# A change to a kernel

A Trainium2 kernel in Tile. Each change is traced through the code before it is run; then its result is given, and at the end why.

## The kernel

This version passes the check below. Parts that the changes do not touch are left out, as marked.

~~~python
from contextlib import ExitStack
import concourse.bass as bass
import concourse.tile as tile
from concourse import mybir
from concourse.masks import make_identity
from concourse._compat import with_exitstack
F32 = mybir.dt.float32
BF16 = mybir.dt.bfloat16
F16 = mybir.dt.float16
AF = mybir.ActivationFunctionType
ALU = mybir.AluOpType
PSUM = bass.MemoryType.PSUM
P = 128
GC = 2
GT = GC * P
D = 512
KD = D // P
E = 1024
KE = E // P
FF = 2048
KF = FF // P
TAPS = 4
HIST = TAPS - 1
A_MIN = -200.0
A_SCALE = 2.0**-40
A_LOG_MAX = 88.0
A_ROUND = 1.5 * 2.0**15
LO_SCALE = 2.0**10
LOG_TERMS = [0.24393907, 0.21398561, 0.28620207, 0.3999871, 0.6666668, 2.0]
MASKED = -(2.0**15)
class Mixer:
    def __init__(self, name, heads, state, c_at, mup_z, mup_conv, eps, norm_after_gate):
        self.name = name
        self.heads = heads
        self.head = E // heads
        self.state = state
# ... lines 37 to 41 left out
        self.tiles = self.conv // P
# ... lines 43 to 46 left out
        self.cols = self.dt0 + heads
        self.c_tile, self.c_part = c_at
MIX_A = Mixer("a", 16, 64, (KE, 64), 1.0, 1.0, 1e-6, True)
MIX_B = Mixer("b", 64, 128, (KE + 1, 0), 0.25, 0.5, 1e-5, False)
# ... lines 51 to 88 left out
):
    nc = tc.nc
    NB, S, _ = x.shape
    NCH = S // P
    NT = NB * NCH
    const = ctx.enter_context(tc.tile_pool(name="const", bufs=1))
    xp = ctx.enter_context(tc.tile_pool(name="xp", bufs=6, reuse_waits="tile"))
    dr = ctx.enter_context(tc.tile_pool(name="dr", bufs=1, space=bass.MemoryType.DRAM))
    wts = ctx.enter_context(tc.tile_pool(name="wts", bufs=1))
    pp = ctx.enter_context(tc.tile_pool(name="pp", bufs=2, reuse_waits="tile"))
# ... lines 99 to 101 left out
    for part in ("a", "f", "b"):
        streams.append([dr.tile([P, D], F32, tag=f"x{part}{i}", name=f"x{part}{i}") for i in range(NT)])
    streams.append([out_rows[i] for i in range(NT)])
    def load_x(src, i, name):
        t = xp.tile([P, D], F32, tag="x", name=name)
        nc.sync.dma_start(t, src[i])
        return t
    def load_big(tag, shape, src, name, parts):
        t = wts.tile(shape, F32, tag=tag, name=name)
        v = src.rearrange("(k p) n -> p k n", p=P)
        for i, (k0, k1, n0, n1) in enumerate(parts):
            eng = nc.sync if i % 2 == 0 else nc.gpsimd
            eng.dma_start(t[:, k0:k1, n0:n1], v[:, k0:k1, n0:n1])
        return t
    first_x = [load_x(x_rows, i, f"x_first{i}") for i in range(GC)]
    ident = const.tile([P, P], F32, tag="ident", name="ident")
    make_identity(nc, ident)
    ones = const.tile([P, P], F32, tag="ones", name="ones")
    nc.vector.memset(ones, 1.0)
    le = const.tile([P, P], F32, tag="le", name="le")
# ... lines 122 to 124 left out
    gt = const.tile([P, P], F32, tag="gt", name="gt")
# ... lines 126 to 128 left out
    later = const.tile([P, P], BF16, tag="later", name="later")
    nc.vector.tensor_scalar(later, le, 1.0, -MASKED, ALU.subtract, ALU.mult)
    ident16 = const.tile([P, P], BF16, tag="ident16", name="ident16")
    nc.vector.tensor_copy(ident16, ident)
    neg_half = const.tile([P, 1], F32, tag="neg_half", name="neg_half")
    nc.vector.memset(neg_half, -0.5)
    cols = const.tile([P, 4 * KD + KF], F32, tag="cols", name="cols")
    ing, inb, png, pnb = (cols[:, n * KD : (n + 1) * KD] for n in range(4))
    d1b = cols[:, 4 * KD :]
    gam, bet = (pp.tile([P, D], F32, tag=tag, name=tag, bufs=1) for tag in ("gam", "bet"))
    def rsqrt(v):
        nc.gpsimd.tensor_tensor(v, v, neg_half[: v.shape[0]], ALU.pow)
    def layer_stats(pool, src, eps, tag, name, out=None):
        n = src.shape[0]
        st = pool.tile([P, 6], F32, tag=f"st_{tag}", name=f"st_{name}")
        nc.vector.bn_stats(st[:n], src)
        mv = pool.tile([P, 2], F32, tag=f"mv_{tag}", name=f"mv_{name}") if out is None else out
        nc.vector.bn_aggr(mv[:n], st[:n])
        nc.vector.tensor_scalar_add(mv[:n, 1:2], mv[:n, 1:2], eps)
        rsqrt(mv[:n, 1:2])
        return mv[:n]
    def normalize(dst, src, mv):
        nc.vector.tensor_scalar(dst, src, mv[:, 0:1], mv[:, 1:2], ALU.subtract, ALU.mult)
    def load_shared():
        for t, v in ((ing, in_gamma), (inb, in_beta), (png, pn_gamma), (pnb, pn_beta), (d1b, d1_b)):
            nc.gpsimd.dma_start(t, v)
        for t, v in ((gam, out_gamma), (bet, out_beta)):
            nc.gpsimd.dma_start(t, v.partition_broadcast(P))
    def mixer(m, in_w, conv_w, conv_b, dt_bias, A_log, Dv, norm_w, out_w, src, dst, first, stats, last_steps={}):
        NH, HD, N = m.heads, m.head, m.state
        HB = 4
        HT = P // HD
        HALF = NH // 2
        CT = max(HD, 32)
        CG = P // CT
        HC = CT // HD
        HW = 2 * HC - 1
        TS = NH // 16
        HP = max(NH, 32)
        LB = 4
        SH = P // N
        SW = E // SH
        NE = 2 * NH + NH // SH
        def state_at(half):
            return (slice(half * N, half * N + N), slice(0, 512)) if SH == 2 else (slice(0, N), slice(half * 512, half * 512 + 512))
        stack = ExitStack()
        with stack:
            wk = stack.enter_context(tc.tile_pool(name=f"wk_{m.name}", bufs=1, reuse_waits="tile"))
            sm = stack.enter_context(tc.tile_pool(name=f"sm_{m.name}", bufs=2, reuse_waits="tile"))
            p_mm = stack.enter_context(tc.tile_pool(name=f"mm_{m.name}", bufs=7, space=PSUM))
            p_y = stack.enter_context(tc.tile_pool(name=f"y_{m.name}", bufs=1, space=PSUM))
            dram = stack.enter_context(tc.tile_pool(name=f"cs_{m.name}", bufs=2, space=bass.MemoryType.DRAM))
            def mm(name):
                return p_mm.tile([P, 512], F32, tag="mm", name=name)
            cuts = [(m.z0, 256), (m.bc0, m.cols), (m.h0, m.h0 + 512), (m.h0 + 512, m.bc0), (256, m.h0)]
            w_in = load_big(
                "w1", [P, KD, m.cols], in_w, f"w_in_{m.name}", [(0, KD, n0, n1) for n0, n1 in cuts]
            )
            q = nc.scalar if first else nc.sync
            Ab = wk.tile([P, NH], F32, tag="Ab", name=f"Ab_{m.name}")
            q.dma_start(Ab, A_log.partition_broadcast(P))
            cw = wk.tile([P, m.tiles, TAPS], F32, tag="cw", name=f"cw_{m.name}")
            q.dma_start(cw, conv_w)
            cb = wk.tile([P, m.tiles], F32, tag="cb", name=f"cb_{m.name}")
            q.dma_start(cb, conv_b)
            dtb = wk.tile([P, NH], F32, tag="dtb", name=f"dtb_{m.name}")
            q.dma_start(dtb, dt_bias.partition_broadcast(P))
            nw = wk.tile([P, KE], F32, tag="nw", name=f"nw_{m.name}")
            nc.sync.dma_start(nw, norm_w)
            Dc = wk.tile([P, KE], F32, tag="Dc", name=f"Dc_{m.name}")
# ... lines 199 to 213 left out
            hdts = [
                wk.tile([P, NH // HC, HW, HD], F32, tag=f"hdt{i}", name=f"hdt_{m.name}_{i}") for i in range(2)
# ... lines 216 to 220 left out
            flags = wk.tile([P, 2 * HB + 3], F32, tag="flags", name=f"flags_{m.name}")
# ... lines 222 to 235 left out
            for i in range(2):
                past = wk.tile([P, TS, P], F16, tag=f"past{i}", name=f"past_{m.name}_{i}")
# ... lines 238 to 241 left out
                upto = wk.tile([P, TS, HB, P], F16, tag=f"upto{i}", name=f"upto_{m.name}_{i}")
# ... lines 243 to 254 left out
            sign = wk.tile([P, 1], F32, tag="sign", name=f"sign_{m.name}")
# ... lines 256 to 259 left out
            def catch_up():
                while later_on:
                    later_on.pop(0)()
            small = []
            def large(*args, **kw):
                nc.tensor.matmul(*args, **kw)
                if small:
                    small.pop(0)()
            def finish(part):
                while any(p is part for p, _ in pending):
                    small.pop(0)()
            pending = []
            def defer(part, steps, first=False):
                runs = []
                for n, step in enumerate(steps):
                    last = n == len(steps) - 1
                    if last:
                        pending.append((part, None))
                    def run(step=step, last=last):
                        step()
                        if last:
                            pending[:] = [p for p in pending if p[0] is not part]
                    runs.append(run)
                small[:] = runs + small if first else small + runs
            class Group:
                def __init__(self, b, g):
                    self.b, self.g = b, g
                    self.tag = f"{m.name}_{b}_{g}"
                    self.xs = []
                    self.early = {}
                    for c in range(GC):
                        i = b * NCH + g * GC + c
                        self.xs.append(first[i] if i < len(first) else load_x(src, i, f"x_{self.tag}_{c}"))
                    tiles = [b * NCH + g * GC + c for c in range(GC)]
                    self.steps = [last_steps[i](i, x) for i, x in zip(tiles, self.xs) if i in last_steps]
            def norm(f, prev):
                tag = f.tag
                mv = sm.tile([P, GC, 3], F32, tag="mv_x", name=f"mv_{tag}")
                def measure(c):
                    st = sm.tile([P, 6], F32, tag="st_x", name=f"st_{tag}_{c}")
                    nc.vector.bn_stats(st, f.xs[c])
                    nc.vector.bn_aggr(mv[:, c, 0:2], st)
                    nc.vector.tensor_scalar_add(mv[:, c, 1:2], mv[:, c, 1:2], 1e-5)
                    rsqrt(mv[:, c, 1:2])
# ... lines 304 to 317 left out
                for c in range(GC):
                    nc.vector.scalar_tensor_tensor(mv[:, c, 2:3], mv[:, c, 0:1], -1.0, mv[:, c, 1:2], ALU.mult, ALU.mult)
                    xn = wk.tile([P, D], F32, tag="xn", name=f"xn_{tag}_{c}", bufs=2)
# ... lines 321 to 326 left out
                xnT = f.xnT = wk.tile([P, KD, HIST + GT], F32, tag="xnT", name=f"xnT_{tag}", bufs=3)
# ... lines 328 to 331 left out
                def turn(c, k, tps={}):
                    if k == 0:
                        tps[c] = mm(f"tpx_{tag}_{c}")
                    nc.tensor.transpose(tps[c][:, k * P : (k + 1) * P], xns[c][:, k * P : (k + 1) * P], ident)
                    if k == KD - 1:
                        nc.scalar.copy(
                            xnT[:, :, HIST + c * P : HIST + (c + 1) * P], tps[c].rearrange("p (k t) -> p k t", k=KD)
                        )
                defer(xnT, [lambda c=c, k=k: turn(c, k) for c in range(GC) for k in range(KD)])
                yield
            def front(f, behind):
# ... lines 343 to 345 left out
                f.Bc = wk.tile([N, GT], F32, tag="Bc", name=f"Bc_{tag}", bufs=2)
                f.Cc = wk.tile([P, GT], F32, tag="Cc", name=f"Cc_{tag}", bufs=2)
                f.hs = []
                us = {}
                def convolve(j):
# ... lines 351 to 359 left out
                    u = us[j] = wk.tile([P, GT], F32, tag="u", name=f"u_{tag}_{j}", bufs=3)
# ... lines 361 to 367 left out
                def silu(j):
                    u = us.pop(j)
                    th = wk.tile([P, GT], F32, tag="th", name=f"th_{tag}_{j}", bufs=2)
# ... lines 371 to 381 left out
                    if j % 2 == 0:
                        f.hs.append(wk.tile([P, 2, GT], F32, tag="h", name=f"h_{tag}_{j}", bufs=8))
                    nc.vector.scalar_tensor_tensor(f.hs[-1][:, j % 2, :], th, 1.0, u, ALU.add, ALU.mult)
                v = sm.tile([P, GC, NH], F32, tag="v", name=f"v_{tag}", bufs=1)
                pds = []
                def project_dt(c, k):
                    if k == 0:
                        pds.append(mm(f"pd_{tag}_{c}"))
                    nc.tensor.matmul(
                        pds[c][:, :NH],
                        xnT[:, k, HIST + c * P : HIST + (c + 1) * P],
                        w_in[:, k, m.dt0 : m.dt0 + NH],
                        start=(k == 0),
                        stop=(k == KD - 1),
                    )
                    if k == KD - 1:
                        nc.vector.tensor_add(v[:, c, :], pds[c][:, :NH], dtb)
# ... lines 399 to 401 left out
                def gate(n):
# ... lines 403 to 415 left out
                    if q == 1:
                        tz = wk.tile([P, 512], F32, tag="t2k", name=f"tz_{tag}_{rr}", bufs=4)
                        nc.scalar.activation(tz, pz, AF.Tanh, scale=gc)
                        later_on.append(lambda: gated(pz, tz))
                def gated(pz, tz):
                    z = wk.tile([P, 2, GT], F32, tag="z", name=f"z_{tag}_{len(f.zs)}", bufs=7)
                    nc.vector.scalar_tensor_tensor(z.rearrange("p e t -> p (e t)"), tz, 1.0, pz, ALU.add, ALU.mult)
                    f.zs.append(z)
                def softplus():
                    finish(v)
                    dt = f.dt = sm.tile([P, GC, NH], F32, tag="dt", name=f"dt_{tag}")
# ... lines 427 to 429 left out
                    exu = wk.tile([P, 512], F32, tag="t2k", name=f"exu_{tag}", bufs=4)
# ... lines 431 to 446 left out
                    a = f.a = sm.tile([P, GC, NH], F32, tag="a", name=f"a_{tag}")
                    nc.vector.tensor_mul(a, dt, Ab.unsqueeze(1).to_broadcast([P, GC, NH]))
                    nc.vector.tensor_scalar(a, a, A_MIN * A_SCALE, 1.0 / A_SCALE, ALU.max, ALU.mult)
                    parts = wk.tile([P, 512], F32, tag="t2k", name=f"parts_{tag}", bufs=4)
# ... lines 451 to 459 left out
                    for c in range(GC):
                        nc.tensor.matmul(
                            pcs[: 2 * HP, c * P : (c + 1) * P],
                            parts[:, c, :, :].rearrange("p i h -> p (i h)"),
                            le,
                            start=True,
                            stop=True,
                        )
                    rows = slice(0, 2 * HP)
                    ncs = wk.tile([P, 512], F32, tag="t2k", name=f"ncs_{tag}", bufs=4)
                    two = wk.tile([P, 2, GT], F16, tag="two", name=f"two_{tag}")
                    nc.scalar.activation(ncs[rows, :GT], pcs[rows, :GT], AF.Identity, scale=sign[rows])
                    nc.scalar.activation(two[rows, 0], pcs[rows, :GT], AF.Identity, scale=sign[rows])
                    nc.vector.tensor_sub(two[rows, 1], ncs[rows, :GT], two[rows, 0])
                    f.cs = dram.tile([GC, 2 * HP // 4, 2, 4, P], F16, tag="cs", name=f"csd_{tag}")
                    for c in range(GC):
                        for j in range(2):
                            nc.sync.dma_start(f.cs[c, :, j], two[rows, j, c * P : (c + 1) * P])
                    yield
                order = [*range(KE, m.tiles), *range(KE)]
                steps = [("gate", n) for n in range(2)] + [("conv", n) for n in range(3)]
                steps += [("gate", n) for n in (2, 3)] + [("conv", n) for n in range(3, len(order))]
                steps += [("gate", n) for n in range(4, 8)]
                more = norm(behind, f if behind.b == f.b else None) if behind is not None else iter(())
                soft = softplus()
                for at, (kind, n) in enumerate(steps):
# ... lines 486 to 500 left out
                yield 0.0
            def heads_of(ap):
                return ap.rearrange("p (h d) -> p h d", d=HD)
            def over_head(ap, parts, n):
                return ap.unsqueeze(2).to_broadcast([parts, n, HD])
            def packed(t, n):
                return t[:, n, 0::2, :]
            def lay_sums(f, c):
                k = f.b * NCH + f.g * GC + c
                past, upto = pasts[k % 2], sums[k % 2]
                upto = upto.rearrange("(r w) t h l -> r w t h l", w=32)
                for i in range(2):
                    rows = f.cs[c, i * HP // 4 : (i * HP + NH) // 4].rearrange("(t r) j h l -> t r j h l", r=4)
                    for j in range(2):
                        nc.sync.dma_start(upto[:, 10 * i + j], rows[:, :, j].rearrange("t r h l -> r t h l"))
                    for r in range(4):
                        p0 = 32 * r + 10 * i + 2
                        nc.sync.dma_start(past[p0 : p0 + 2 * HB], rows[:, r].rearrange("t j h l -> (j h) t l"))
            state = {"S": None, "tail": iter(())}
            def tail(f, c, sqs):
                i = f.b * NCH + f.g * GC + c
                tag = f"{m.name}_{i}"
                cols = slice(c * P, (c + 1) * P)
                pout = mm(f"pout_{tag}")
                ssq = mm(f"ssq_{tag}")
                for e in range(KE):
                    on = dict(start=(e == 0), stop=(e == KE - 1))
                    nc.tensor.matmul(pout, f.hs[e // 2][:, e % 2, cols], w_out[:, e, :], **on)
                    if e >= KE - 2:
                        nc.tensor.matmul(
                            ssq[:, 0:1], sqs[0][:, e - KE + 2, :], ones[:, 0:1], start=(e == KE - 2), stop=(e == KE - 1)
                        )
                po = wk.tile([P, D], F32, tag="t2k", name=f"out_{tag}", bufs=4)
                rs = sm.tile([P, 1], F32, tag="rs", name=f"rs_{tag}", bufs=1)
                def leave():
                    nc.scalar.copy(po, pout)
                    nc.vector.tensor_scalar(rs, ssq[:, 0:1], 1.0 / E, m.eps, ALU.mult, ALU.add)
                    rsqrt(rs)
                later_on.append(leave)
                yield
                nc.vector.tensor_scalar_mul(rs, rs, gc)
                nc.vector.scalar_tensor_tensor(f.xs[c], po, rs, f.xs[c], ALU.mult, ALU.add)
                later_on.append(lambda: nc.scalar.dma_start(dst[i], f.xs[c]))
                layer_stats(sm, f.xs[c], 1e-5, "g", f"g{tag}", out=stats[:, i, 0:2])
                later_on.append(
                    lambda: nc.vector.scalar_tensor_tensor(
                        stats[:, i, 2:3], stats[:, i, 0:1], -1.0, stats[:, i, 1:2], ALU.mult, ALU.mult
                    )
                )
                yield
            def prologue(f, c):
                i = f.b * NCH + f.g * GC + c
                tag = f"{m.name}_{i}"
                cols = slice(c * P, (c + 1) * P)
                hdt = hdts[i % 2]
                got = {}
                def turn(half, q):
                    if q == 0:
                        got["tp"] = mm(f"tph_{tag}_{half}")
                    tp = got["tp"]
                    nc.tensor.transpose(tp[:, q * P : (q + 1) * P], f.hs[half * 2 + q // 2][:, q % 2, cols], ident)
                    if q < 3:
                        return
                    n = slice(half * HALF // HC, (half + 1) * HALF // HC)
                    nc.vector.tensor_mul(
                        packed(hdt, n),
                        tp.rearrange("p (n u d) -> p n u d", u=HC, d=HD),
                        f.dt[:, c, half * HALF : (half + 1) * HALF]
                        .rearrange("p (n u) -> p n u", u=HC)
                        .unsqueeze(3)
                        .to_broadcast([P, HALF // HC, HC, HD]),
                    )
                    later_on.append(lambda: skip(half))
                def skip(half):
                    for e in range(4 * half, 4 * half + 4):
                        h = f.hs[e // 2][:, e % 2, cols]
                        nc.scalar.activation(h, h, AF.Identity, scale=Dc[:, e : e + 1])
                def sums_of(q):
                    if q == 0:
                        got["misc"] = mm(f"misc_{tag}")
                    misc = got["misc"]
                    if q == 0:
                        nc.tensor.matmul(misc[:, :P], f.Bc[:, cols], f.Cc[:N, cols], start=True, stop=True)
                    elif q < 3:
                        nc.tensor.matmul(
                            misc[:, P + (q - 1) * NH : P + q * NH], (le, gt)[q - 1], f.a[:, c, :], start=True, stop=True
                        )
                    elif q == 3:
                        for i in range(SH):
                            nc.tensor.matmul(
                                misc[i * N : i * N + N, P + 2 * NH : P + NE],
                                ones[:, :N],
                                f.a[:, c, i * NH // SH : (i + 1) * NH // SH],
                                start=True,
                                stop=True,
                                skip_group_check=True,
                            )
                    else:
                        nc.tensor.transpose(misc[:, P + NE : P + NE + N], f.Bc[:, cols], ident[:N, :N])
                        Gm = wk.tile([P, P], F32, tag="Gm", name=f"Gm_{tag}", bufs=2)
                        nc.vector.tensor_mul(Gm, misc[:, :P], le)
                        ea = sm.tile([P, NE], F32, tag="ea", name=f"ea_{tag}", bufs=2)
                        nc.scalar.activation(ea, misc[:, P : P + NE], AF.Exp)
                        Bt = wk.tile([P, N], F32, tag="Bt", name=f"Bt_{tag}", bufs=2)
                        nc.scalar.copy(Bt, misc[:, P + NE : P + NE + N])
                        f.early[c] = Gm, ea, Bt
                return [lambda q=q: sums_of(q) for q in range(5)] + [
                    lambda half=half, q=q: turn(half, q) for half in range(2) for q in range(4)
                ]
            def chunk(f, c, following):
                ci = f.g * GC + c
                i = f.b * NCH + ci
                tag = f"{m.name}_{i}"
                cols = slice(c * P, (c + 1) * P)
                begin, end = ci == 0, ci == NCH - 1
                hs, zs, a, Bc, Cc = f.hs, f.zs, f.a, f.Bc, f.Cc
                past, upto = pasts[i % 2], sums[i % 2]
                last = state["tail"]
                hdt = hdts[i % 2]
                finish(f)
                Gm, ea, Bt = f.early[c]
                el, er, et = ea[:, :NH], ea[:, NH : 2 * NH], ea[:, 2 * NH :]
                if c + 1 < GC:
                    defer(f, prologue(f, c + 1))
                def decays(t):
                    sg = [mm(f"seg_{tag}_{t}_{r}").rearrange("p (h l) -> p h l", h=HB) for r in range(4)]
                    for r in range(4):
                        for q in range(2):
                            at = slice(64 * q, 64 * q + 64)
                            nc.tensor.matmul(
                                sg[r][at, :, at],
                                ident16[at, at],
                                later[at, at].unsqueeze(1).to_broadcast([64, HB, 64]),
                                start=True,
                                stop=False,
                                skip_group_check=True,
                            )
                    for r in range(4):
                        rows = slice(32 * r, 32 * r + 21)
                        nc.tensor.matmul(
                            sg[r], past[rows, t, :], upto[rows, t], start=False, stop=True, skip_group_check=True
                        )
                    Ls = []
                    for r0 in (0, 2):
                        L = wk.tile([P, 2, HB, P], F32, tag="L", name=f"L_{tag}_{t}_{r0}", bufs=LB)
                        for r in range(2):
                            nc.scalar.activation(L[:, r], sg[r0 + r], AF.Exp)
                        Ls.append(L)
                    return Ls
                def weigh(Ls):
                    for L in Ls:
                        Lr = L.rearrange("p r h l -> p (r h) l")
                        nc.vector.tensor_mul(Lr, Lr, Gm.unsqueeze(1).to_broadcast([P, 2 * HB, P]))
                def inner(t, Ls, half, py, started):
                    for n in range(2 * HB):
                        if CG == 4:
                            u, cg = divmod(n, CG)
                            e, r, hq = 2 * t + half, cg // 2, cg % 2 * 2 + u
                        else:
                            r, hq = divmod(n, HB)
                            e, cg, u = 4 * half + 2 * r + hq // 2, hq % 2, 0
                        h = e * HT + cg * HC + u
                        nc.tensor.matmul(
                            py[cg * CT : (cg + 1) * CT, e % 4, :],
                            hdt[:, h // HC, u : u + HC, :],
                            Ls[half][:, r, hq, :],
                            start=not started[cg],
                            stop=False,
                            skip_group_check=True,
                        )
                        started[cg] = True
                tmps = []
                def from_state():
                    pos = []
                    for half in range(2):
                        rows, hsl = state_at(half)
                        po = mm(f"po_{tag}_{half}")
                        nc.tensor.matmul(po, Cc[rows, cols], state["S"][rows, hsl], start=True, stop=True)
                        pos.append(po)
                    for half, po in enumerate(pos):
                        tmp = wk.tile([P, 512], F32, tag="yo", name=f"yo_{tag}_{half}", bufs=2)
                        nc.vector.tensor_mul(
                            heads_of(tmp), heads_of(po), over_head(el[:, half * HALF : (half + 1) * HALF], P, HALF)
                        )
                        tmps.append(tmp)
                def open_y(half):
                    py = p_y.tile([P, 4, P], F32, tag="y", name=f"py_{tag}_{half}")
                    if not begin:
                        for q in range(4):
                            nc.tensor.matmul(
                                py[:, q, :],
                                tmps[half][:, q * P : (q + 1) * P],
                                ident,
                                start=(q == 0),
                                stop=False,
                                is_transpose=True,
                                skip_group_check=True,
                            )
                    return py, [not begin] * CG
                sqs = []
                def close_y(half, py):
                    sq = wk.tile([P, 4, P], F32, tag="sq", name=f"sq_{tag}_{half}", bufs=2)
                    for r in range(2):
                        yh = hs[half * 2 + r][:, :, cols]
                        nc.vector.tensor_add(yh, py[:, 2 * r : 2 * r + 2, :], yh)
                        sr = sq[:, 2 * r : 2 * r + 2, :]
                        if not m.norm_after_gate:
                            nc.scalar.activation(sr, yh, AF.Square)
                        nc.gpsimd.tensor_mul(yh, yh, zs[half * 2 + r][:, :, cols])
                        if m.norm_after_gate:
                            later_on.append(
                                lambda sr=sr, yh=yh: nc.scalar.activation(sr, yh, AF.Square, scale=gc)
                            )
                    sqs.append(sq)
                def to_state():
                    if end:
                        state["S"] = None
                        return
                    for q in range(2 // SH):
                        pst = mm(f"pst_{tag}_{q}")
                        for half in range(q, q + SH):
                            rows, hsl = state_at(half)
                            nc.tensor.matmul(
                                pst[rows],
                                Bt,
                                hdr[:, half * 512 : half * 512 + 512],
                                start=True,
                                stop=True,
                                skip_group_check=True,
                            )
                        if begin:
                            nc.vector.tensor_copy(Sp[:, hsl], pst)
                        else:
                            nc.vector.tensor_add(Sp[:, hsl], Sp[:, hsl], pst)
                    state["S"] = Sp
                state.pop("fold", lambda: None)()
# ... lines 737 to 740 left out
                if not end:
                    hdr = wk.tile([P, E], F32, tag="hdr", name=f"hdr_{tag}")
                    nc.gpsimd.tensor_mul(
                        hdr.rearrange("p (n u d) -> p n u d", u=HC, d=HD),
                        packed(hdt, slice(0, NH // HC)),
                        er.rearrange("p (n u) -> p n u", u=HC).unsqueeze(3).to_broadcast([P, NH // HC, HC, HD]),
                    )
                    if begin:
                        Sp = wk.tile([P, SW], F32, tag="S", name=f"S_{tag}")
                    else:
                        Sp = state["S"]
                        nc.gpsimd.tensor_mul(heads_of(Sp), heads_of(Sp), over_head(et, P, NH // SH))
                yield 2.0
                weigh(L0)
                if CG == 4:
                    L1 = decays(1)
                    next(last, None)
                    yield 2.2
                    weigh(L1)
                    py, on = open_y(0)
                    for half in range(2):
                        inner(0, L0, half, py, on)
# ... lines 763 to 777 left out
                    for half in range(2):
                        inner(3, L3, half, py, on)
                    close_y(1, py)
                else:
                    next(last, None)
# ... lines 783 to 785 left out
                    for half in range(2):
                        py, on = open_y(half)
                        inner(0, L0, half, py, on)
                        close_y(half, py)
                        yield 3.8
                if following is not None:
                    lay_sums(*following)
                def fold():
                    nc.vector.tensor_add(sqs[0], sqs[0], sqs[1])
                    nc.vector.tensor_add(sqs[0][:, :2], sqs[0][:, :2], sqs[0][:, 2:])
# ... lines 796 to 837 left out
    def ffn(r, src, dst, stats, filling, bias_on_pe):
        CG = P // 32
        KQ = KF // CG
        leaves = r == 0
        stack = ExitStack()
        with stack:
            wk = stack.enter_context(tc.tile_pool(name=f"wk_f{r}", bufs=1, reuse_waits="tile"))
            sm = stack.enter_context(tc.tile_pool(name=f"sm_f{r}", bufs=4, reuse_waits="tile"))
            p_tp = stack.enter_context(tc.tile_pool(name=f"tp_f{r}", bufs=2, space=PSUM))
            p_g = stack.enter_context(tc.tile_pool(name=f"g_f{r}", bufs=2, space=PSUM))
            p_t = stack.enter_context(tc.tile_pool(name=f"t_f{r}", bufs=2, space=PSUM))
            p_c = stack.enter_context(tc.tile_pool(name=f"c_f{r}", bufs=2, space=PSUM))
            def load_tile(i, name):
                t = wk.tile([P, D], F32, tag="x", name=name, bufs=10)
                nc.sync.dma_start(t, src[i])
                return t
            def row(src, tag, parts=P):
                t = wk.tile([parts, D], F32, tag=tag, name=f"{tag}_{r}")
                nc.gpsimd.dma_start(t, src.partition_broadcast(parts))
                return t
            gw = wk.tile([P, KD, D], F32, tag="gw", name=f"gw_{r}")
# ... lines 859 to 861 left out
            w_d1 = wts.tile([P, KD, FF], F32, tag="w1", name=f"d1_{r}")
            xl = wk.tile([NB, D], F32, tag="row", name=f"xl_{r}")
            w_agg = wk.tile([P, KD, D], F32, tag="aggbc", name=f"agg_{r}")
            d2_rows = d2_w.rearrange("(s r) n -> s r n", s=2)
            w_d2 = [wts.tile([P, KE, D], F32, tag="w2", name=f"d2a_{r}")]
            w_d2.append(wk.tile([P, KE, D], F32, tag="d2b_w", name=f"d2b_w_{r}"))
            v_d1 = d1_w.rearrange("(k p) n -> p k n", p=P)
            ahead = {}
            with tc.manual_schedule(engines={mybir.EngineType.SP}):
# ... lines 871 to 879 left out
                for w, v in zip(w_d2, d2_rows):
                    nc.sync.dma_start(w, v.rearrange("(k p) n -> p k n", p=P))
            def spread(ap):
                return ap.unsqueeze(2).to_broadcast([P, ap.shape[1], NB])
            def zero_columns(tag, n):
                t = wk.tile([P, n, 32], F32, tag=tag, name=f"{tag}_{r}")
                nc.gpsimd.memset(t, 0.0)
                return t
            tnT = zero_columns("tnT", KD)
            hT = zero_columns("hT", KF)
            sums = wk.tile([P, NB], F32, tag="sums", name=f"sums_{r}")
# ... lines 891 to 893 left out
            def to_columns(src, n, name):
                tp = p_c.tile([P, 512], F32, tag="c", name=name)
                for k in range(n):
                    nc.tensor.transpose(
                        tp[:, k * NB : (k + 1) * NB], src[:, k * P : (k + 1) * P], ident[:NB, :NB]
                    )
                return tp[:, : n * NB].rearrange("p (k b) -> p k b", k=n)
            def bank(name):
                return p_t.tile([P, D], F32, tag="t", name=name)
            def split_project(src, weight, name):
# ... lines 904 to 915 left out
                rows = wk.tile([P, D], F32, tag="rows", name=f"rows_{name}", bufs=2)
# ... lines 917 to 925 left out
            th = wk.tile([NB, D], F32, tag="thought", name=f"thought_{r}")
# ... lines 927 to 929 left out
            for s in range(4):
                tag = f"{r}_{s}"
                tn = wk.tile([NB, D], F32, tag="row", name=f"tn_{tag}")
# ... lines 933 to 945 left out
                hr = wk.tile([P, D], F32, tag="rows", name=f"hr_{tag}", bufs=2)
                nc.scalar.copy(hr, ps)
                tp = p_c.tile([P, 512], F32, tag="c", name=f"tph_{tag}")
# ... lines 949 to 959 left out
            def normed(i, xi, name):
                xn = wk.tile([P, D], F32, tag="xn", name=name, bufs=6)
                nc.scalar.activation(xn, xi, AF.Identity, bias=stats[:, i, 2:3], scale=stats[:, i, 1:2])
                return xn
            def turn_tile(i, xn):
                tag = f"{r}_{i}"
                tp = p_tp.tile([P, 512], F32, tag="tp", name=f"tpg_{tag}")
                for k in range(KD):
                    nc.tensor.transpose(tp[:, k * P : (k + 1) * P], xn[:, k * P : (k + 1) * P], ident)
                xnT = wk.tile([P, KD, P], F32, tag="xnT", name=f"xnT_f{tag}", bufs=2)
                nc.scalar.copy(xnT.rearrange("p k t -> p (k t)"), tp)
                return xnT
            def project_gate(i, xnT):
                tag = f"{r}_{i}"
                ps = p_g.tile([P, 512], F32, tag="g", name=f"g_ps_{tag}")
                for k in range(KD):
                    nc.tensor.matmul(ps, xnT[:, k, :], gw[:, k, :], start=(k == 0), stop=(k == KD - 1 and not bias_on_pe))
                if bias_on_pe:
                    nc.tensor.matmul(ps, ones[0:1, :], gb[0:1, :], start=False, stop=True)
                return ps
            kept = {}
            for i in filling:
# ... lines 982 to 984 left out
                if leaves:
                    nc.vector.tensor_add(ps, ps, gb)
                    sg = wk.tile([P, D], F32, tag="sg", name=f"sg_{tag}", bufs=4)
                    nc.scalar.activation(sg, ps, AF.Tanh, scale=0.5)
                    kept[i] = dr.tile([P, D], F32, tag=f"sg{i}", name=f"sgd_{tag}")
                    nc.sync.dma_start(kept[i], sg)
                else:
                    kept[i] = wk.tile([P, D], F32, tag="kept", name=f"kept_{tag}", bufs=len(filling))
                    nc.vector.tensor_copy(kept[i], ps)
            w_bc = wk.tile([P, KD, D], F32, tag="aggbc", name=f"bc_{r}")
            nc.sync.dma_start(w_bc, bc_w.rearrange("(k p) n -> p k n", p=P))
            nc.vector.tensor_scalar_mul(bcb, bcb, 0.5)
            thT = wk.tile([P, KD, NB], F32, tag="thT", name=f"thT_{r}")
# ... lines 998 to 1001 left out
            hb = wk.tile([NB, D], F32, tag="row", name=f"hb_{r}")
            nc.vector.scalar_tensor_tensor(hb, ps[:NB], 0.5, bcb, ALU.mult, ALU.add)
            hbd = dr.tile([NB, D], F32, tag="hb", name=f"hbd_{r}")
            nc.sync.dma_start(hbd, hb)
            hbc = {}
            def halves(b):
                if b not in hbc:
                    pool, n = (pp, 2) if leaves else (wk, NB)
                    hbc[b] = pool.tile([P, D], F32, tag="hbc", name=f"hbc_{r}_{b}", bufs=n)
                    nc.sync.dma_start(hbc[b], hbd[b].partition_broadcast(P))
                return hbc[b]
            class Tile:
                def __init__(self, i, resumed):
                    self.i, self.resumed = i, resumed
                    self.tag = f"{r}_{i}"
                    self.x = load_tile(i, f"x_{'g' if resumed else 'f'}{self.tag}")
                def normalize(self):
                    self.xn = normed(self.i, self.x, f"xn_{'g' if self.resumed else 'f'}{self.tag}")
                def turn(self):
                    if not self.resumed:
                        self.xnT = turn_tile(self.i, self.xn)
                def project(self):
                    if not self.resumed:
                        self.th = project_gate(self.i, self.xnT)
                def add_bias(self):
                    if not self.resumed and not bias_on_pe:
                        nc.vector.tensor_add(self.th, self.th, gb)
                def tanh(self):
                    if self.resumed:
                        self.th = p_c.tile([P, D], F32, tag="c", name=f"th_{self.tag}")
                        nc.scalar.activation(self.th, kept[self.i], AF.Tanh, scale=0.5)
                    else:
                        nc.scalar.activation(self.th, self.th, AF.Tanh, scale=0.5)
                def weigh(self):
                    self.sg = wk.tile([P, D], F32, tag="sg", name=f"sc_{self.tag}", bufs=4)
                    nc.vector.scalar_tensor_tensor(
                        self.sg, self.th, 1.0, halves(self.i // NCH), ALU.add, ALU.mult
                    )
                def add(self):
                    nc.gpsimd.tensor_add(self.sg, self.xn, self.sg)
                def add_beta(self):
                    nc.gpsimd.tensor_add(self.x, self.x, bet)
                def measure(self):
                    self.mo = sm.tile([P, 3], F32, tag="mo", name=f"mo_{self.tag}")
                    layer_stats(sm, self.sg, 1e-6, "o", f"o{self.tag}", out=self.mo[:, 0:2])
                def shift(self):
                    mo = self.mo
                    nc.vector.scalar_tensor_tensor(mo[:, 2:3], mo[:, 0:1], -1.0, mo[:, 1:2], ALU.mult, ALU.mult)
                def scale(self):
                    self.no = bank(f"no_{self.tag}")
                    nc.scalar.activation(
                        self.no, self.sg, AF.Identity, bias=self.mo[:, 2:3], scale=self.mo[:, 1:2]
                    )
                def leave(self):
                    nc.vector.tensor_mul(self.no, self.no, gam)
                    nc.vector.tensor_add(self.x, self.no, self.x)
                    nc.sync.dma_start(dst[self.i], self.x)
# ... lines 1059 to 1094 left out
            def last_step(i, xi):
                tag = f"{r}_{i}"
                hb_i = halves(i // NCH)
                sg = pp.tile([P, D], F32, tag="sgl", name=f"sgl_{tag}")
                nc.sync.dma_start(sg, kept[i])
                def steps():
                    nc.vector.scalar_tensor_tensor(sg, sg, 1.0, hb_i, ALU.add, ALU.mult)
                    o = pp.tile([P, D], F32, tag="o", name=f"o_{tag}", bufs=1)
# ... lines 1103 to 1114 left out
    stats = [pp.tile([P, NT, 3], F32, tag="stats", name=f"stats_{r}") for r in range(2)]
# ... lines 1116 to 1121 left out
def _columns(v):
    return v.reshape(-1, P).T
def _taps(w):
    return w.reshape(-1, P, TAPS).transpose(1, 0, 2)
_A, _B, _F = "L0_attn_a_", "L0_attn_b_", "L0_ffn_"
_INS = [
# ... lines 1128 to 1161 left out
def kernel(**inputs):
# ... lines 1163 to 1167 left out
    for name, lay in _INS:
# ... lines 1169 to 1171 left out
        args.append(nc.dram_tensor(f"in_{name}", a.shape, mybir.dt.from_np(a.dtype), kind="ExternalInput").ap())
    shape = inputs[_A + "x"].shape
    args.append(nc.dram_tensor("out_0", shape, F32, kind="ExternalOutput").ap())
# ... lines 1175 to 1179 left out
~~~

## The check

Each version is built for the chip and then run in the instruction-level simulator with its race detector on. The run must end, and the outputs must be finite and agree with the reference within bounds. A version can fail by a data race, a semaphore race, a deadlock, NaN or inf, wrong values, a read of memory that it has not written, or a refusal by the build. The simulator fills memory that was never written with NaN and refuses most reads of bytes that still belong to an earlier tile. Tile gives a tile its slot at its first write; tiles of one tag take their slots in the order in which the code first writes them, while other ready work may be reordered; a deadlock over slots is found when the kernel is built.

## Change 1, to the kernel above

~~~diff
--- before.py
+++ after.py
@@ -168,9 +168,11 @@
         LB = 4
         SH = P // N
         SW = E // SH
-        NE = 2 * NH + NH // SH
-        def state_at(half):
-            return (slice(half * N, half * N + N), slice(0, 512)) if SH == 2 else (slice(0, N), slice(half * 512, half * 512 + 512))
+        NL = NH if SH == 1 else 0
+        NE = NL + NH + NH // SH
+        def of_half(ap, i):
+            w = ap.shape[-1] // KE
+            return ap.rearrange("p (q i w) -> p i q w", i=SH, w=w)[:, i]
         stack = ExitStack()
         with stack:
             wk = stack.enter_context(tc.tile_pool(name=f"wk_{m.name}", bufs=1, reuse_waits="tile"))
@@ -287,6 +289,7 @@
                     self.tag = f"{m.name}_{b}_{g}"
                     self.xs = []
                     self.early = {}
+                    self.els_at = {}
                     for c in range(GC):
                         i = b * NCH + g * GC + c
                         self.xs.append(first[i] if i < len(first) else load_x(src, i, f"x_{self.tag}_{c}"))
@@ -471,6 +474,15 @@
                     nc.scalar.activation(ncs[rows, :GT], pcs[rows, :GT], AF.Identity, scale=sign[rows])
                     nc.scalar.activation(two[rows, 0], pcs[rows, :GT], AF.Identity, scale=sign[rows])
                     nc.vector.tensor_sub(two[rows, 1], ncs[rows, :GT], two[rows, 0])
+                    if SH == 2:
+                        pel = mm(f"pel_{tag}")
+                        for c in range(GC):
+                            nc.tensor.matmul(pel[:NH, c * P : (c + 1) * P], a[:, c, :], le, start=True, stop=True)
+                        elh = wk.tile([NH, GT], F32, tag="elh", name=f"elh_{tag}")
+                        nc.scalar.activation(elh, pel[:NH, :GT], AF.Exp)
+                        f.els = dram.tile([GC, NH, P], F32, tag="els", name=f"els_{tag}")
+                        for c in range(GC):
+                            nc.sync.dma_start(f.els[c], elh[:, c * P : (c + 1) * P])
                     f.cs = dram.tile([GC, 2 * HP // 4, 2, 4, P], F16, tag="cs", name=f"csd_{tag}")
                     for c in range(GC):
                         for j in range(2):
@@ -516,6 +528,14 @@
                     for r in range(4):
                         p0 = 32 * r + 10 * i + 2
                         nc.sync.dma_start(past[p0 : p0 + 2 * HB], rows[:, r].rearrange("t j h l -> (j h) t l"))
+                if SH == 2 and f.g * GC + c > 0:
+                    el = f.els_at[c] = wk.tile([P, NH // 2, P], F32, tag="elb", name=f"elb_{m.name}_{k}", bufs=2)
+                    rows = f.els[c].rearrange("(q i u) l -> i q (u l)", i=SH, u=HT)
+                    for i in range(SH):
+                        nc.sync.dma_start(
+                            el[i * N : i * N + N].rearrange("p (q u) l -> p q (u l)", u=HT),
+                            rows[i].unsqueeze(0).to_broadcast([N, KE // SH, HT * P]),
+                        )
             state = {"S": None, "tail": iter(())}
             def tail(f, c, sqs):
                 i = f.b * NCH + f.g * GC + c
@@ -581,16 +601,17 @@
                     misc = got["misc"]
                     if q == 0:
                         nc.tensor.matmul(misc[:, :P], f.Bc[:, cols], f.Cc[:N, cols], start=True, stop=True)
-                    elif q < 3:
-                        nc.tensor.matmul(
-                            misc[:, P + (q - 1) * NH : P + q * NH], (le, gt)[q - 1], f.a[:, c, :], start=True, stop=True
-                        )
+                    elif q == 1:
+                        if NL:
+                            nc.tensor.matmul(misc[:, P : P + NL], le, f.a[:, c, :], start=True, stop=True)
+                    elif q == 2:
+                        nc.tensor.matmul(misc[:, P + NL : P + NL + NH], gt, f.a[:, c, :], start=True, stop=True)
                     elif q == 3:
                         for i in range(SH):
                             nc.tensor.matmul(
-                                misc[i * N : i * N + N, P + 2 * NH : P + NE],
+                                misc[i * N : i * N + N, P + NL + NH : P + NE],
                                 ones[:, :N],
-                                f.a[:, c, i * NH // SH : (i + 1) * NH // SH],
+                                of_half(f.a[:, c, :], i),
                                 start=True,
                                 stop=True,
                                 skip_group_check=True,
@@ -619,7 +640,7 @@
                 hdt = hdts[i % 2]
                 finish(f)
                 Gm, ea, Bt = f.early[c]
-                el, er, et = ea[:, :NH], ea[:, NH : 2 * NH], ea[:, 2 * NH :]
+                el, er, et = ea[:, :NL], ea[:, NL : NL + NH], ea[:, NL + NH :]
                 if c + 1 < GC:
                     defer(f, prologue(f, c + 1))
                 def decays(t):
@@ -671,11 +692,18 @@
                         started[cg] = True
                 tmps = []
                 def from_state():
+                    if SH == 2:
+                        Cs = wk.tile([P, NH // 2, P], F32, tag="Cs", name=f"Cs_{tag}")
+                        spread = Cc[:, cols].unsqueeze(1).to_broadcast([P, NH // 2, P])
+                        nc.vector.tensor_mul(Cs, f.els_at[c], spread)
+                        tmps[:] = [Cs, state["S"]]
+                        return
                     pos = []
                     for half in range(2):
-                        rows, hsl = state_at(half)
                         po = mm(f"po_{tag}_{half}")
-                        nc.tensor.matmul(po, Cc[rows, cols], state["S"][rows, hsl], start=True, stop=True)
+                        nc.tensor.matmul(
+                            po, Cc[:, cols], state["S"][:, half * 512 : half * 512 + 512], start=True, stop=True
+                        )
                         pos.append(po)
                     for half, po in enumerate(pos):
                         tmp = wk.tile([P, 512], F32, tag="yo", name=f"yo_{tag}_{half}", bufs=2)
@@ -685,6 +713,22 @@
                         tmps.append(tmp)
                 def open_y(half):
                     py = p_y.tile([P, 4, P], F32, tag="y", name=f"py_{tag}_{half}")
+                    if SH == 2 and not begin:
+                        Cs, S = tmps
+                        on = [False] * CG
+                        for q in range(2):
+                            for i, cg in ((0, 0), (1, 1), (0, 1), (1, 0)):
+                                j = (2 * half + q) * HT + cg
+                                nc.tensor.matmul(
+                                    py[cg * CT : (cg + 1) * CT, 2 * q + i, :],
+                                    S[i * N : i * N + N, j * HD : (j + 1) * HD],
+                                    Cs[i * N : i * N + N, j, :],
+                                    start=not on[cg],
+                                    stop=False,
+                                    skip_group_check=True,
+                                )
+                                on[cg] = True
+                        return py, on
                     if not begin:
                         for q in range(4):
                             nc.tensor.matmul(
@@ -718,12 +762,12 @@
                         return
                     for q in range(2 // SH):
                         pst = mm(f"pst_{tag}_{q}")
-                        for half in range(q, q + SH):
-                            rows, hsl = state_at(half)
+                        hsl = slice(q * 512, q * 512 + 512)
+                        for i in range(SH):
                             nc.tensor.matmul(
-                                pst[rows],
+                                pst[i * N : i * N + N],
                                 Bt,
-                                hdr[:, half * 512 : half * 512 + 512],
+                                of_half(hdr, i) if SH == 2 else hdr[:, hsl],
                                 start=True,
                                 stop=True,
                                 skip_group_check=True,
@@ -745,11 +789,11 @@
                         packed(hdt, slice(0, NH // HC)),
                         er.rearrange("p (n u) -> p n u", u=HC).unsqueeze(3).to_broadcast([P, NH // HC, HC, HD]),
                     )
-                    if begin:
-                        Sp = wk.tile([P, SW], F32, tag="S", name=f"S_{tag}")
-                    else:
-                        Sp = state["S"]
-                        nc.gpsimd.tensor_mul(heads_of(Sp), heads_of(Sp), over_head(et, P, NH // SH))
+                    Sp = state["S"]
+                    if begin or SH == 2:
+                        Sp = wk.tile([P, SW], F32, tag="S", name=f"S_{tag}", bufs=SH)
+                    if not begin:
+                        nc.gpsimd.tensor_mul(heads_of(Sp), heads_of(state["S"]), over_head(et, P, NH // SH))
                 yield 2.0
                 weigh(L0)
                 if CG == 4:
~~~

### Trace

1. Hunks in order.
- `NL`, `NE`, `of_half` replace `state_at`. Mixer a: NH=16, HD=64, N=64, SH=2, SW=512, HT=2, CT=64, CG=2, HC=1, NL=0, NE=24. Mixer b: NH=64, HD=16, N=128, SH=1, CG=4, NL=64, NE=192 as before.
- `els_at` dict added on `Group`.
- `softplus`: new PSUM tile `pel` (tag "mm"), SBUF `elh` [16,256], DRAM `els` [2,16,128] with bufs=2.
- `lay_sums`: new SBUF `elb` [128,8,128] with bufs=2, filled by two broadcast DMAs.
- `sums_of`: column offsets in `misc` move, and q==3 uses `of_half`.
- `chunk`: the slices `el, er, et` move.
- `from_state`: for SH==2 a new `Cs` [128,8,128] with bufs=1; for SH==1 the slices are written out.
- `open_y`: for SH==2, eight matmuls into `py` from `S` and `Cs` on partition halves.
- `to_state`: `of_half(hdr, i)` into `pst[i*N : i*N+N]`.
- `Sp`: a fresh tile each chunk for SH==2, tag "S" with bufs=SH.

2. Mixer b. Does it change? `misc[:, P : P+64]`, `[P+64 : P+128]` and `[P+128 : P+192]` equal the old offsets. `of_half` with i=1 in the rearrange has w=8, q=8 and covers all 64 columns in order. `po` reads `Cc[:, cols]` and `S[:, half*512:...]`, equal to the old slice(0,128). `Sp` has bufs=1 at `begin` and is otherwise `state["S"]` scaled in place. Mixer b computes the same values.

3. New state layout for a. `of_half(hdr, i)`: w=1024/8=128, q=4, so it picks E-tiles e=2q+i. Column block j=2q+u of partition half i holds head (2q+i)*2+u. For `et`, `of_half(f.a[:, c, :], i)` has w=2, q=4, giving head 4q+2i+u, which is the same head. Its output `misc[i*64 : i*64+64, 128+16 : 128+24]` is 8 columns. `ea` holds er at 0:16 and et at 16:24; the transpose goes to columns 152:216. The empty slice `ea[:, :0]` is formed but never used for SH==2. The layouts agree.

4. `elh` and `elb`. The matmul takes `a[:, c, :]` as stationary [128,16] and `le` as moving, so `pel[h, l]` = sum over s of a[s,h]·le[s,l]. The old `el` was le^T·a, the same cumulative sum transposed. `pel[:16, 0:128]` and `[128:256]` are single start/stop matmuls, so the second clears only bits, and the Exp reads only written columns. `"(q i u) l -> i q (u l)"` gives head 4q+2i+u, and `el` index (q u)=j matches step 3. Both DMAs together write all 128 partitions. The source repeats while the destination does not, which is allowed.

5. Who writes `els_at[c]` before `from_state` reads it? `lay_sums(*following)` runs in the previous chunk, under `f.g * GC + c > 0`, which is `not begin`. It already reads `f.cs`, which is traced after the `els` writes with no `yield` between them, so `f.els` exists. The call sites of `from_state` and `to_state` (lines 737-740, 763-777, 783-785) are left out. With bufs=2, `elb` for chunk k+1 is written while chunk k's copy was consumed earlier by `tensor_mul(Cs, ...)`. No slot cycle forms.

6. `Cs` reads `Cc[:, cols]` on all 128 partitions. The old `from_state` read `Cc[rows, cols]` with rows 0:64 and 64:128 for a, so both halves are written and hold C. Both SBUF inputs start at partition 0. `Cs` has bufs=1; its readers are `open_y(0)` and `open_y(1)` of the same chunk, traced before the next chunk's write.

7. `S` slots. Chunk 0 writes slot 0 by `tensor_copy(Sp[:, hsl], pst)` with hsl=0:512. Chunk 1 writes slot 1 by the GpSimd scale, reading slot 0. `open_y` of chunk 1 reads slot 0 through `tmps`, which `from_state` fills from `state["S"]`. Chunk 2 takes slot 0 after chunk 1's `open_y(1)`. The `end` chunk allocates nothing. Two slots suffice.

8. Index check in `open_y`. half=0, q=0: j=cg, slot 2q+i=i, so e=i and the head is 2e+cg. By step 3, half i with j=2q'+u holds head 4q'+2i+u; with q'=0, u=cg this is 2i+cg, a match. half=1, q=1: q'=3, head 12+2i+cg, and e=4+2+i gives 12+2i+cg, a match. In `inner`, `e % 4` and `cg` address the same places.

9. Written-bits. `py` is [128,4,128] fp32, 2 KiB per partition, one bank. Order for q=0:
- (0,0): start, partitions 0:64, slot 0.
- (1,1): start, partitions 64:128, slot 1.
- (0,1): partitions 64:128, slot 0, bits clear, overwrite.
- (1,0): partitions 0:64, slot 1, overwrite.

For q=1 slots 2 and 3 have clear bits and are overwritten. The two starts clear different quadrants, so neither loses the other's data. `on` returns [True, True] and `inner` accumulates. The arithmetic is right.

10. Row tiles. Operands `S[i*64 : i*64+64]` and `Cs[i*64 : ...]` put i=0 on array rows 0:64 and i=1 on rows 64:128, which are two row tiles. The Trainium skill, "PSUM — Partial Sum Buffer", states that different row tiles cannot access one bank at the same time and that software must synchronise them. It reports measured collisions when two row tiles write one bank × quadrant. Its summary offers the bank, or at least the quadrant, as the guard. Is any such pair unordered here? Adjacent pairs are:
- (0,0)→(1,1): different rows, different quadrants.
- (1,1)→(0,1): rows 64:128 then rows 0:64, both writing partitions 64:128 of the `py` bank.
- (0,1)→(1,0): different rows, different quadrants.
- (1,0) of q=0 → (0,0) of q=1: different rows, both writing partitions 0:64.

The second and fourth pairs share bank and quadrants from different row tiles, back to back, 128 columns each.

11. Does anything order those pairs? They write different slots (1 versus 0, 1 versus 2), so no data dependency joins them. Tile gives two TensorE instructions queue order only. The Trainium skill, "TensorE: Matmul & The Clock Gate", states that matmuls start and end in program order but that those on different row groups run concurrently, a few ns apart. Program order therefore does not separate the writes. `skip_group_check=True` adds no wait. The old `from_state` gave each row half its own tile `po_{tag}_{half}`, hence its own bank, and that separation goes with the removed block. In `decays` the two row tiles of the `ident16` matmuls write partitions 0:64 and 64:128, which are different quadrants, so that code does not cover the new case. The conflict arises at chunk ci=1 of mixer a. Whether the builder rejects this pattern at build time is not in the printed lines.

12. Space. For a the new SBUF per partition is `elh` 1 KiB, `elb` 8 KiB, `Cs` 4 KiB and a second `S` 2 KiB; `yo` drops 4 KiB, for a net of +11 KiB. The total cannot be formed because shapes are left out. Mixer b has a wider `w_in` (tag "w1", sized to the maximum over all its tiles), which leaves an overflow possible but unproven. PSUM stays at 7+1 banks; `pel` is released by its Exp.

13. Weighing. Indices, bits, slots and first reads close in steps 2 to 9. The one fault that the printed lines establish is the pair of TensorE writes from different row tiles into the same bank and quadrants of `py`, with no semaphore between them, on every non-first chunk of mixer a. A build refusal for space or for this pattern would come earlier but is only possible. The forecast is a PSUM bank conflict reported as a data race.

Verdict before the run: it fails with a data race (chance of passing: 22 in 100).

### Result

The version failed with a data race.

~~~text
PsumBankConflict: PSUM bank conflict (core 0): PE WRITE(py_a_1_0_1035) and the earlier PE WRITE(py_a_1_0_1035) both use PSUM bank 7, partitions 64-95, and nothing orders them: the earlier instruction is PE instruction #274 and engine PE is only synchronized with PE instructions through #254. PSUM collision: two Tensor Engine matmuls from different row tiles (stationary operands at SBUF partitions 64 and 0, tiling mode 64x64) write the same PSUM bank quadrant (partitions 64-127 and 64-127) without ordering. The PE array runs different row tiles of one tiling mode concurrently; on trn2 this is NRT error 1004 (PSUM_COLLISION) at 4 or more fp32 columns per matmul and silently wrong sums at 1-2 columns.
Prior Instruction I-1037 :  PE Matmult out=[dt.float32@py_a_1_0_1035_set+32896:[[512, 64], [1, 128]]] in=[dt.float32@Cs_a_1_909_set+65664:[[1024, 64], [1, 128]], dt.float32@S_a_0_647_set+32832:[[512, 64], [1, 64]]] start_tensor_calc=True stop_tensor_calc=False tile_size=(64, 64) tile_position=(64, 64) 
Current Instruction I-1038 :  PE Matmult out=[dt.float32@py_a_1_0_1035_set+32768:[[512, 64], [1, 128]]] in=[dt.float32@Cs_a_1_909_set+128:[[1024, 64], [1, 128]], dt.float32@S_a_0_647_set+64:[[512, 64], [1, 64]]] start_tensor_calc=False stop_tensor_calc=False tile_size=(64, 64) tile_position=(0, 64) 
~~~

## Trying a fix

Steps 10 and 11 found this fault. I-1037 is their (1,1) matmul, stationary rows at 64, slot 1; I-1038 is (0,1), rows at 0, slot 0. Both write partitions 64-127 of bank 7. The repair gives each row half one column half, by head parity.

~~~diff
--- before.py
+++ after.py
@@ -172,5 +172,5 @@
         NE = NL + NH + NH // SH
         def of_half(ap, i):
-            w = ap.shape[-1] // KE
+            w = ap.shape[-1] // (SH * KE)
             return ap.rearrange("p (q i w) -> p i q w", i=SH, w=w)[:, i]
         stack = ExitStack()
@@ -531,9 +531,9 @@
                 if SH == 2 and f.g * GC + c > 0:
                     el = f.els_at[c] = wk.tile([P, NH // 2, P], F32, tag="elb", name=f"elb_{m.name}_{k}", bufs=2)
-                    rows = f.els[c].rearrange("(q i u) l -> i q (u l)", i=SH, u=HT)
+                    rows = f.els[c].rearrange("(j i) l -> i j l", i=SH)
                     for i in range(SH):
                         nc.sync.dma_start(
-                            el[i * N : i * N + N].rearrange("p (q u) l -> p q (u l)", u=HT),
-                            rows[i].unsqueeze(0).to_broadcast([N, KE // SH, HT * P]),
+                            el[i * N : i * N + N],
+                            rows[i].unsqueeze(0).to_broadcast([N, NH // SH, P]),
                         )
             state = {"S": None, "tail": iter(())}
@@ -717,11 +717,11 @@
                         Cs, S = tmps
                         on = [False] * CG
-                        for q in range(2):
-                            for i, cg in ((0, 0), (1, 1), (0, 1), (1, 0)):
-                                j = (2 * half + q) * HT + cg
+                        for q in range(4):
+                            for cg in range(CG):
+                                j = 4 * half + q
                                 nc.tensor.matmul(
-                                    py[cg * CT : (cg + 1) * CT, 2 * q + i, :],
-                                    S[i * N : i * N + N, j * HD : (j + 1) * HD],
-                                    Cs[i * N : i * N + N, j, :],
+                                    py[cg * CT : (cg + 1) * CT, q, :],
+                                    S[cg * N : cg * N + N, j * HD : (j + 1) * HD],
+                                    Cs[cg * N : cg * N + N, j, :],
                                     start=not on[cg],
                                     stop=False,
~~~

Half i now holds head 2j+i in block j for `hdr`, `et` and `elb` alike, so rows 0:64 write only partitions 0:64 of `py` and rows 64:128 only 64:128. Tile sizes and slot counts stay; mixer b keeps w=8. New risks are the one-element inner dimension of `of_half(f.a[:, c, :], i)` and a later fault in left-out lines that the collision hid. A pass is likely. Chance of passing: 83 in 100.

The patched version passed the check.

The run confirms that the `py` writes no longer collide and that the outputs agree with the reference; the patched version was not run on a chip. The patch cures the fault: row half `cg` writes only its own column half, so the pairs that the message does not name go too. No wait or bank is added, and the transposed-state path stays with eight matmuls per half. The three hunks were tested only together, and no other printed place shows the slip.

## Why change 1 failed

The rule is in the message and in the Trainium skill, "PSUM — Partial Sum Buffer": different row tiles of one tiling mode must not write one bank quadrant without synchronisation, even at disjoint columns. The skill measured error 1004 from 4 fp32 columns up, and these matmuls write 128, so the same error is to be expected on a chip. Before the change, `open_y` filled `py` by full-height transposes through `ident`, with one row tile, and `from_state` gave each row half its own `po` tile.

The trace in hindsight. Steps 10 and 11 named the reported pair, its chunk and the missing order, and both hold. The list in step 10 is of adjacent matmuls only: (0,0) and (1,0) of one `q`, two matmuls further apart, also write partitions 0:64 of `py` from different row tiles, and nothing orders them either.

The first run settles two doubts: the build accepted the pattern (step 11), and the net of about +11 KiB (1+8+4+2−4) fitted (step 12). Step 12 left out that `ea` shrinks from 40 to 24 columns, which saves 128 bytes per partition over its two slots. The other pair of step 10, (1,0)→(0,0), was not reported because the run stopped earlier.

Steps 5 and 7 rested on the left-out call sites of `from_state` and `to_state`, and step 6 inferred the writes of `Cc` from the old reads; the pass of the patched version bears these out. The head map of steps 3, 4 and 8 and the matmul order of step 9 were replaced by the patch, so the failing version's values were not run to comparison.

To carry over. When a change issues matmuls whose operands start at different SBUF partitions (different row tiles) into one PSUM tile, list each pair by row tile and output quadrant. Row tiles of one tiling mode that write the same bank quadrant need separate PSUM tiles, something that orders the writes, or a layout in which each row tile keeps to its own quadrants, even when their columns are disjoint.
